# Graph diffusion, expert FFN, GRU message passing, and expert LSTM layers

A Trainium2 kernel in raw Bass, and a series of changes to it. Each change is traced through the code, then its result is given.

The kernel updates 256 node rows of width 512, held as two tiles of 128, through a diffusion layer, a routed FFN layer, an edge-message layer with a gated update and a routed LSTM layer. Weights arrive in chunks through `raw`; Scalar writes the high part into `whi`, Vector the remainder into `wlo`, and the Tensor engine adds three partial products per block in PSUM banks `B[0]` to `B[7]`. In each routed layer eight experts run in a software pipeline of gather, first product, transpose, second product and weighted sum, followed by up to three further jobs for experts with more than 128 rows. Pool supplies one-hot rows, roots and parameter loads. Every engine has its own instruction block, and hand-written semaphores such as `hi_cut`, `lo_cut`, `chunk_used` and `xt_sb` order them.

## The inputs

The reference program's inputs, by name, type and shape:

~~~text
x: float32 [256, 512]
src: int32 [4352]
dst: int32 [4352]
edge_attr_128: float32 [4352, 128]
L0_gnn_W: float32 [512, 512]
L0_gnn_b: float32 [512]
L0_gnn_diffusion_weights: float32 [4]
L0_ffn_gw1: float32 [512, 256]
L0_ffn_gb1: float32 [256]
L0_ffn_gw2: float32 [256, 8]
L0_ffn_gb2: float32 [8]
L0_ffn_we1: float32 [8, 512, 1024]
L0_ffn_be1: float32 [8, 1024]
L0_ffn_we2: float32 [8, 1024, 512]
L0_ffn_be2: float32 [8, 512]
L1_gnn_W1: float32 [512, 640]
L1_gnn_b1: float32 [512]
L1_gnn_W2: float32 [512, 512]
L1_gnn_b2: float32 [512]
L1_gnn_W_ih: float32 [1536, 512]
L1_gnn_W_hh: float32 [1536, 512]
L1_gnn_b_ih: float32 [1536]
L1_gnn_b_hh: float32 [1536]
L1_gnn_gamma: float32 [512]
L1_gnn_beta: float32 [512]
L1_gnn_run_mean: float32 [512]
L1_gnn_run_var: float32 [512]
L1_ffn_router_w: float32 [512, 8]
L1_ffn_router_b: float32 [8]
L1_ffn_Wi: float32 [8, 512, 2048]
L1_ffn_Wh: float32 [8, 512, 2048]
L1_ffn_b: float32 [8, 2048]
L1_ffn_Wo: float32 [8, 512, 512]
L1_ffn_bo: float32 [8, 512]
~~~

## The kernel

This version passes the check below. Parts that the changes do not touch are left out, as marked.

~~~python
import numpy as np
import concourse.bass as bass
from concourse import mybir
from contextlib import ExitStack
P = 128
T = 256
NT = T // P
D = 512
KB = D // P
E = 8
MORE = 2 * T // (P + 1)
EDGES = 4352
ET = EDGES // P
C = 512
EPS = 1e-5
RAW = 4
SPL = 4
HOT0 = 16
GRP = 4
NG = -(-ET // GRP)
HOT1 = 5
GATH = 5
SUMS = 2
MSG = 3
EAHEAD = 3
EBANKS = 4
FFN_IN, FFN_OUT = 2, 2
LSTM_IN, LSTM_OUT = 3, 1
# ... lines 29 to 36 left out
FFN_ORDER = moe_order("ffn", FFN_IN, FFN_OUT)
LSTM_ORDER = moe_order("lstm", LSTM_IN, LSTM_OUT)
EC = FFN_IN + FFN_OUT
GNN_ORDER = [("gnn", "W1")] + [("gnn", "Whh", g) for g in range(3)] + [("gnn", "W2")] \
    + [("gnn", "Wih", g) for g in range(3)]
ORDER = [("L0", "W")] + FFN_ORDER + GNN_ORDER + LSTM_ORDER
CHUNK = {key: n for n, key in enumerate(ORDER)}
# ... lines 44 to 46 left out
STORE = [("L0", "W")] + moe_store("ffn", FFN_IN) + GNN_ORDER + moe_store("lstm", LSTM_IN)
PLACE = {key: n for n, key in enumerate(STORE)}
def build(nc, A, out, node_rows):
    f32, f32r, bf16, i32, u32 = (mybir.dt.float32, mybir.dt.float32r, mybir.dt.bfloat16,
                                 mybir.dt.int32, mybir.dt.uint32)
    ALU = mybir.AluOpType
    ACT = mybir.ActivationFunctionType
    AX = mybir.AxisListType.X
    ctx = ExitStack()
    with ctx:
        def sb(name, shape, dt=f32, stack=ctx):
            return stack.enter_context(nc.sbuf_tensor(name, shape, dt))
        def sem(name):
            return ctx.enter_context(nc.semaphore(name))
# ... lines 61 to 101 left out
        with ExitStack() as st:
# ... lines 103 to 108 left out
            hT_lo = sb("hT_lo", [P, 2 * KB, P], f32r, st)
            y_hi = sb("y_hi", [P, D], f32r, st)
            y_lo = sb("y_lo", [P, D], f32r, st)
            G = sb("G", [P, 2, NT, P], f32r, st)
            GT = sb("GT", [P, 3, T], f32r, st)
            wslot = sb("wslot", [P, 3], f32, st)
            sel_v = sb("sel_v", [2 * E, E, P], f32, st)
            sel_a = sb("sel_a", [2 * E, E, P], f32, st)
            sel = sb("sel", [2 * E, E, P], f32r, st)
            b_hi = sb("b_hi", [2 * E, 3 * C], f32r, st)
            b_rows = sb("b_rows", [2 * E, 3 * C], f32r, st)
            alpha = sb("alpha", [2 * E, 1], f32, st)
            hid = sb("hid", [P, 2, T], f32, st)
# ... lines 122 to 187 left out
        B = [ctx.enter_context(nc.psum_tensor(f"bank{i}", [P, C], f32)) for i in range(8)]
        def quarters(bank):
            return bank[:, :].rearrange("p (k t) -> p k t", k=KB)
# ... lines 191 to 217 left out
        def further_jobs(eng, number, before, job):
            def run_from(e):
                if e + 1 == E + MORE:
                    job(e, False)
                    return
                with eng.If(number > e + 1 - E):
                    job(e, True)
                    run_from(e + 1)
                with eng.If(number < e + 2 - E):
                    job(e, False)
            with eng.If(number > 0):
                before(True)
                run_from(E)
            with eng.If(number < 1):
                before(False)
        def both_tiles(eng, n, first_tile, value, chunk):
            if n == 0:
                eng.wait_ge(first_tile, value)
            else:
                eng.wait_ge(chunk_used, chunk + 1)
# ... lines 238 to 262 left out
            def chunk(self, kind, e, c):
                if e >= E:
                    return self.end + EC * (e - E) + (c if kind == "in" else self.n_in + c)
                return self.base + self.at[(self.tag, kind, e, c)]
# ... lines 267 to 270 left out
            def last_in(self, e):
                return self.chunk("in", e, self.n_in - 1)
            def last_out(self, e):
                return self.chunk("out", e, self.n_out - 1)
# ... lines 275 to 341 left out
        def _(pool):
# ... lines 343 to 350 left out
            def root(layer):
                pool.wait_ge(var_ok, layer + 1)
                pool.tensor_tensor(rstd[:, :], var_eps[:, :], minus_half[:, :], ALU.pow).then_inc(rstd_ok, 1)
# ... lines 354 to 384 left out
            pool.iota(g1_it[:, :, :], [[0, 3], [0, P]], base=0, channel_multiplier=1,
                      allow_small_or_imprecise_dtypes=True).then_inc(gate["par"], 1)
            for n in range(NT):
                pool.wait_ge(g1["a_sb"], n + 1)
                pool.dma_start(node_rows[n * P:(n + 1) * P, :], A_sb[:, n, :]).then_inc(g1["a_out"], 16)
            def hot(t):
                if t >= HOT1:
                    pool.wait_ge(g1["sum_ps"], t - HOT1 + 1)
                pool.tensor_scalar(onehot[:, t % HOT1, :], iota_t[:, :], dst_f[:, t:t + 1], None,
                                   ALU.is_equal).then_inc(g1["hot_even"], 1)
# ... lines 395 to 404 left out
            for n in range(NT):
                bn_link(pool.tensor_tensor(x[:, n, :], x[:, n, :], g2b[:, :], ALU.add))
                pool.tensor_tensor(x[:, n, :], x[:, n, :], xn[:, n, :], ALU.add).then_inc(g1["x_base"], 1)
            root(3)
            pool.iota(sel_v[:, :, :], [[-1, E], [0, P]], base=0, channel_multiplier=1,
                      allow_small_or_imprecise_dtypes=True).then_inc(gate["par"], 1)
            moe_params(A["lstm_b"], A["L1_ffn_bo"])
        @block.scalar
        def _(act):
            def cut_hi(n):
                act.wait_ge(raw_in[n % RAW], 16 * (n // RAW + 1))
                if n >= SPL:
                    act.wait_ge(chunk_used, n - SPL + 1)
                act.activation(whi[n % SPL][:, :, :], raw[n % RAW][:, :, :], ACT.Copy).then_inc(hi_cut, 1)
            def more_hi(run, q):
                act.wait_ge(run.more_in[(q - run.end) % RAW], 16 * ((q - run.end) // RAW + 1))
                act.wait_ge(*run.used(q - SPL))
                act.activation(whi[q % SPL][:, :, :], raw[q % RAW][:, :, :], ACT.Copy)\
                   .then_inc(run.more_hi, 1)
            done = [0]
            def cut_to(n):
                while done[0] < n:
                    cut_hi(done[0])
                    done[0] += 1
            def xT_copy(layer, dst):
                for n in range(NT):
                    act.wait_ge(xt_ps, NT * layer + n + 1)
                    act.activation(dst[:, n, :, :], quarters(B[5 - n]), ACT.Copy).then_inc(xt_sb, 1)
            def experts(run):
                def cuts(upto):
                    cut_to(min(upto, run.base + len(run.order)))
                def xe(e):
                    act.wait_ge(run.gather_ps, e + 1)
                    act.activation(xe_hi[:, :, :], quarters(B[6]), ACT.Copy).then_inc(run.xe_cut, 1)
                def outputs(e):
                    act.wait_ge(*run.used(run.last_out(e)))
                    act.wait_ge(run.gt_sb, e + 1)
                    act.activation(y_hi[:, :], B[7][:, :], ACT.Copy,
                                   scale=wslot[:, e % 3:e % 3 + 1]).then_inc(run.y_cut, 1)
                def turned(e):
                    for b in range(run.banks_h):
                        act.wait_ge(run.hT_ps, run.banks_h * e + b + 1)
                        act.activation(hT_hi[:, KB * b:KB * b + KB, :], quarters(B[5 - b]),
                                       ACT.Copy).then_inc(run.hT_hi, 1)
                def results(e):
                    if run.layer == 0:
                        for c in range(2):
                            act.wait_ge(*run.used(run.chunk("in", e, c)))
                            act.activation(act3[:, c, :], B[2 + c][:, :], ACT.Gelu).then_inc(run.h_ok, 1)
                        return
                    for c, f in ((0, ACT.Sigmoid), (1, ACT.Tanh), (2, ACT.Sigmoid)):
                        act.wait_ge(*run.used(run.chunk("in", e, c)))
                        act.activation(act3[:, c, :], B[2 + c][:, :], f).then_inc(run.gates, 1)
                        if e + 1 < E and c < 2:
                            cuts(run.chunk("in", e, c) + SPL + 1)
                    act.wait_ge(run.h_ok, 2 * e + 1)
                    act.activation(act3[:, 1, :], act3[:, 0, :], ACT.Tanh).then_inc(run.gates, 1)
                def more_cuts(first, upto):
                    for q in range(max(first, run.end), upto):
                        more_hi(run, q)
# ... lines 465 to 478 left out
                        number = act.value_load(more_i[run.layer][0:1, 0:1], min_val=0, max_val=MORE)
                        with act.If(number > 0):
                            xe(E)
                    cuts(run.last_in(step) + SPL + 1)
                outputs(E - 2)
                turned(E - 1)
                def before(followed):
                    if followed:
                        more_cuts(run.end, run.last_out(E - 2) + SPL + 1)
                    outputs(E - 1)
                def job(e, followed):
                    more_cuts(run.last_out(E - 2) + SPL + 1 if e == E else run.chunk("out", e, 0),
                              run.last_out(e) + 1)
                    results(e)
                    if followed:
                        xe(e + 1)
                    turned(e)
                    if followed:
                        more_cuts(run.chunk("in", e + 1, 0), run.last_in(e + 1) + 1)
                    outputs(e)
                further_jobs(act, number, before, job)
            cut_to(1)
            for n in range(NT):
                act.wait_ge(xt_ps, n + 1)
                act.activation(g0_xT_hi[:, n, :, :], quarters(B[5 - n]), ACT.Copy).then_inc(g0["xT_hi"], 1)
            cut_to(2)
            for i in range(3):
# ... lines 506 to 516 left out
            def gating(nth):
                act.wait_ge(xn_ok, NT * (2 * nth - 1) + NT)
                xT_copy(2 * nth - 1, xnT)
                cut_to(SPL if nth == 1 else CHUNK[LSTM_ORDER[0]] + SPL)
                act.activation(xn_hi[:, :, :], xn[:, :, :], ACT.Copy).then_inc(gate["xn_cut"], 1)
                act.wait_ge(par1, PAR1[nth - 1])
                n = 2 * C if nth == 1 else 3 * C
                act.activation(b_hi[:, 0:n], b_raw[:, 0:n], ACT.Copy).then_inc(gate["xn_cut"], 1)
                if nth == 1:
                    for b in range(2):
                        act.wait_ge(gate["hid_ps"], b + 1)
                        act.activation(hid[:, b, :], B[2 + b][:, 0:T],
                                       ACT.Relu, bias=gb1[:, b:b + 1]).then_inc(gate["hid_sb"], 1)
                    act.wait_ge(gate["shift"], 1)
                    act.activation(pr[:, :, :], lg[:, :, :], ACT.Exp).then_inc(gate["exp"], 1)
                act.wait_ge(gate["d"], nth)
                act.activation(tw[:, :, 1], tw[:, :, 0], ACT.Exp).then_inc(gate["dexp"], 1)
# ... lines 534 to 562 left out
            for t in range(ET):
                act.wait_ge(g1["mp"], t + 1)
                if t >= MSG:
                    act.wait_ge(g1["sum_ps"], t - MSG + 1)
                act.activation(m_hi[:, t % MSG, :], mp[:, t % SUMS, :], ACT.Relu).then_inc(g1["m_hi"], 1)
                if t % GRP == 1 and t // GRP + 1 < NG and t >= GRP:
                    ea_cut(t // GRP + 1)
            for n in range(NT):
                act.wait_ge(g1["s1T_ps"], n + 1)
                act.activation(aT_hi[:, n, :, :], quarters(B[6 + n]), ACT.Copy).then_inc(g1["aT"], 1)
            cut_to(first + 2 * SPL - 1)
            for n in range(NT):
                gh_copy(2, n)
            cut_to(first + 2 * SPL)
            for n in range(NT):
                act.wait_ge(g1["aggT_ps"], n + 1)
                act.activation(aT_hi[:, n, :, :], quarters(B[6 + n]), ACT.Copy).then_inc(g1["aT"], 1)
            cut_to(first + 2 * SPL + 1)
            for n in range(NT):
                for g in range(2):
                    act.wait_ge(g1["rz_in"], 2 * n + g + 1)
                    act.activation(rz[:, n, g, :], rz[:, n, g, :], ACT.Sigmoid).then_inc(g1["rz"], 1)
                act.wait_ge(g1["n_in"], n + 1)
                act.activation(rz[:, n, 2, :], rz[:, n, 2, :], ACT.Tanh).then_inc(g1["n"], 1)
            cut_to(first + 2 * SPL + 3)
            gating(2)
            experts(lstm)
        @block.vector
        def _(dve):
            link = Chain(dve, dve_chain)
            def cut_lo(n):
                dve.wait_ge(hi_cut, n + 1)
                dve.tensor_tensor(wlo[n % SPL][:, :, :], raw[n % RAW][:, :, :],
                                  whi[n % SPL][:, :, :].bitcast(f32), ALU.subtract).then_inc(lo_cut, 1)
            def more_lo(run, q):
                dve.wait_ge(run.more_hi, q - run.end + 1)
                dve.tensor_tensor(wlo[q % SPL][:, :, :], raw[q % RAW][:, :, :],
                                  whi[q % SPL][:, :, :].bitcast(f32), ALU.subtract).then_inc(run.more_lo, 1)
            done = [0]
            def cut_to(n):
                while done[0] < n:
                    cut_lo(done[0])
                    done[0] += 1
            def layernorm(layer):
                for n in range(1 if layer == 3 else 0, NT):
                    ins = dve.bn_stats(stats[:, n, :], x[:, n, :])
                link(ins)
                for n in range(NT):
                    ins = dve.bn_aggr(mv[:, n, :], stats[:, n, :])
                link(ins)
                dve.tensor_scalar(var_eps[:, :], mv[:, :, 1], EPS, None, ALU.add).then_inc(var_ok, 1)
                dve.wait_ge(rstd_ok, layer + 1)
                for n in range(NT):
                    dve.tensor_scalar(xn[:, n, :], x[:, n, :], mv[:, n, 0:1], rstd[:, n:n + 1],
                                      ALU.subtract, ALU.mult).then_inc(xn_ok, 1)
# ... lines 618 to 661 left out
            for n in range(NT):
                dve.scalar_tensor_tensor(out=g0_adj[:, n, :], in0=g0_sum[:, n, :], scalar=1.0,
                                         in1=eye2[:, n, :], op0=ALU.min, op1=ALU.add).then_inc(g0["adj"], 1)
            dve.wait_ge(g0["adj"], NT)
            link(dve.tensor_reduce(g0_rs[:, :], g0_adj[:, :, :].bitcast(f32), AX, ALU.add))
# ... lines 667 to 669 left out
            for i in range(3):
                for n in range(NT):
                    dve.wait_ge(g0["ps"], NT * i + n + 1)
                    dve.scalar_tensor_tensor(out=g0_cur[:, n, :], in0=B[diffusion_bank(i, n)][:, :],
                                             scalar=g0_rinv[:, n:n + 1], in1=g0_wh[:, i, n, :],
                                             op0=ALU.mult, op1=ALU.add).then_inc(g0["cur"], 1)
                    if i < 2:
                        dve.wait_ge(g0["cut"], NT * (i + 1) + n + 1)
                        dve.tensor_tensor(g0_lo[:, n, :], g0_cur[:, n, :], g0_hi[:, n, :].bitcast(f32),
                                          ALU.subtract).then_inc(g0["lo"], 1)
                    else:
                        dve.wait_ge(g0["cur"], NT * 3 + n + 1)
# ... lines 682 to 686 left out
                    cut_to(2 + i)
            dve.drain().then_inc(layer_done, 1)
            def gating(nth):
                layernorm(2 * nth - 1)
                dve.tensor_scalar(tri[:, 0:P], iota_t[:, 0:P], node_id[:, 0:1], None, ALU.is_gt)
                dve.memset(tri[:, P:T], 1.0)
                cut_to(SPL if nth == 1 else CHUNK[LSTM_ORDER[0]] + 3)
                dve.wait_ge(gate["xn_cut"], 2 * nth - 1)
                dve.tensor_tensor(xn_lo[:, :, :], xn[:, :, :], xn_hi[:, :, :].bitcast(f32), ALU.subtract)
                dve.wait_ge(par1, PAR1[0])
                dve.wait_ge(gate["lg_ps"], nth)
                ps = B[6][:, 0:NT * E].rearrange("p (n e) -> p n e", n=NT)
                dst = lg if nth == 1 else pr
# ... lines 700 to 715 left out
                link(ins)
                dve.tensor_tensor(tw[:, :, 0], top[:, :, 1], top[:, :, 0], ALU.subtract).then_inc(gate["d"], 1)
                link(dve.tensor_copy(topf[:, :, :], topi[:, :, :]))
                link(dve.tensor_tensor(oh[:, :, :, :],
# ... lines 720 to 726 left out
                link(dve.tensor_scalar(tw[:, :, 2], tw[:, :, 1], 1.0, None, ALU.add))
                link(dve.reciprocal(tw[:, :, 2], tw[:, :, 2]))
                link(dve.tensor_tensor(tw[:, :, 3], tw[:, :, 1], tw[:, :, 2], ALU.mult))
                link(dve.tensor_tensor(oh[:, :, :, :], oh[:, :, :, :],
                                       tw[:, :, 2:4].unsqueeze(3).to_broadcast([P, NT, 2, E]), ALU.mult))
                link(dve.tensor_tensor(comb[:, :, :], oh[:, :, 0, :], oh[:, :, 1, :], ALU.add))
                dve.wait_ge(gate["pos_ps"], nth)
                ps = B[6][:, 32:32 + NT * E].rearrange("p (n e) -> p n e", n=NT)
                link(dve.tensor_tensor(posm[:, :, :], ps, penal[:, :, :], ALU.add))
                dve.tensor_scalar(over[:, :], B[6][:, 64:64 + E], float(P), None, ALU.is_gt).then_inc(gate["route"], 1)
            def bias_rows(nth):
                dve.wait_ge(gate["par"], 1 if nth == 1 else 3)
                link(dve.tensor_scalar(sel_a[:, :, :], sel_v[:, :, :], 0.0, None, ALU.is_equal))
# ... lines 740 to 744 left out
                dve.scalar_tensor_tensor(out=b_rows[:, 0:n], in0=b_hi[:, 0:n].bitcast(f32),
                                         scalar=alpha[:, 0:1], in1=b_raw[:, 0:n],
                                         op0=ALU.mult, op1=ALU.add).then_inc(gate["rows"], 1)
            def more_experts(nth):
                dve.wait_ge(gate["route"], nth)
# ... lines 750 to 758 left out
            def experts(run):
                more_link = Chain(dve, more_chain[run.layer])
                def cuts(upto):
                    cut_to(min(upto, run.base + len(run.order)))
# ... lines 763 to 769 left out
                    ins.then_inc(run.g_built, 1)
                def xe(e):
                    dve.wait_ge(run.xe_cut, 2 * e + 1)
                    dve.tensor_tensor(xe_lo[:, :, :], quarters(B[6]), xe_hi[:, :, :].bitcast(f32),
                                      ALU.subtract).then_inc(run.xe_cut, 1)
                    dve.wait_ge(run.turn_ps, e + 1)
                    dve.tensor_copy(GT[:, e % 3, :], B[5][:, 0:T])
                    dve.tensor_copy(wslot[:, e % 3:e % 3 + 1], B[5][:, T:T + 1]).then_inc(run.gt_sb, 1)
                def outputs(e):
                    dve.wait_ge(run.y_cut, 2 * e + 1)
                    dve.wait_ge(run.gt_sb, e + 1)
                    dve.scalar_tensor_tensor(out=y_lo[:, :], in0=B[7][:, :], scalar=wslot[:, e % 3:e % 3 + 1],
                                             in1=y_hi[:, :].bitcast(f32), op0=ALU.mult,
                                             op1=ALU.subtract).then_inc(run.y_cut, 1)
                def turned(e):
                    for b in range(run.banks_h):
                        dve.wait_ge(run.hT_hi, run.banks_h * e + b + 1)
                        dve.tensor_tensor(hT_lo[:, KB * b:KB * b + KB, :], quarters(B[5 - b]),
                                          hT_hi[:, KB * b:KB * b + KB, :].bitcast(f32),
                                          ALU.subtract).then_inc(run.hT_lo, 1)
                def results(e):
                    if run.layer == 1:
                        if e + 1 < E:
                            cuts(run.chunk("in", e, 0) + SPL + 1)
                        dve.wait_ge(run.gates, 4 * e + 2)
                        dve.tensor_tensor(act3[:, 0, :], act3[:, 0, :], act3[:, 1, :], ALU.mult)\
                           .then_inc(run.h_ok, 1)
                        if e + 1 < E:
                            cuts(run.chunk("in", e, 1) + SPL + 1)
                        dve.wait_ge(run.gates, 4 * e + 4)
                        dve.tensor_tensor(act3[:, 2, :], act3[:, 2, :], act3[:, 1, :], ALU.mult)\
                           .then_inc(run.h_ok, 1)
                def more_cuts(first, upto):
                    for q in range(max(first, run.end), upto):
                        more_lo(run, q)
                def prepare(e):
                    job = e - E
                    for n in range(NT):
                        for i, table in enumerate((posm, comb)):
                            ins = dve.tensor_tensor(prod[:, NT * i + n, :], table[:, n, :],
                                                    picked[:, job, :], ALU.mult)
                    more_link(ins)
                    more_link(dve.tensor_reduce(more_pc[:, job, :], prod[:, :, :], AX, ALU.add))
                    expert = ids[0:2 * E, 1 + job:2 + job]
                    dve.tensor_scalar(sel_m[:, 0, :], sel_v[:, 0, :], expert, None, ALU.is_equal)
                    more_link(dve.tensor_scalar(sel_m[:, 1, :], sel_v[:, 0, :], float(E), expert,
                                                ALU.subtract, ALU.is_equal))
                    more_link(dve.tensor_tensor(sel_more[:, job, :], sel_m[:, 0, :], sel_m[:, 1, :], ALU.max))
                    build_g(e)
                build_g(0)
# ... lines 820 to 844 left out
                    cuts(run.last_in(step) + SPL + 1)
                    if run.layer == 0 and step == 3:
                        dve.wait_ge(g1["bn"], 2)
                        dve.reciprocal(g2v[:, :], g2v[:, :]).then_inc(g1["bn"], 1)
                outputs(E - 2)
                turned(E - 1)
                def before(followed):
                    if followed:
                        more_cuts(run.end, run.last_out(E - 2) + SPL + 1)
                    outputs(E - 1)
                    if not followed:
                        dve.wait_ge(run.sum_ps, E)
                def job(e, followed):
                    if followed:
                        prepare(e + 1)
                    more_cuts(run.last_out(E - 2) + SPL + 1 if e == E else run.chunk("out", e, 0),
                              run.last_out(e) + 1)
                    results(e)
                    if followed:
                        xe(e + 1)
                    turned(e)
                    if followed:
                        more_cuts(run.chunk("in", e + 1, 0), run.last_in(e + 1) + 1)
                    outputs(e)
                    if not followed:
                        dve.wait_ge(run.sum_ps, e + 1)
                further_jobs(dve, number, before, job)
                for n in range(NT):
                    ins = dve.tensor_tensor(x[:, n, :], x[:, n, :], B[n][:, :], ALU.add)
                link(ins)
            def comb_turned(nth):
                dve.wait_ge(gate["combT"], 2 * nth - 1)
                dve.tensor_copy(combT[:, :], B[7][0:E, 0:T]).then_inc(gate["combT"], 1)
            gating(1)
            experts(ffn)
            dve.drain().then_inc(layer_done, 1)
            layernorm(2)
            first = CHUNK[("gnn", "W1")]
            cut_to(first + 1)
            dve.wait_ge(xt_sb, 3 * NT)
            for n in range(NT):
                dve.tensor_tensor(g1_xT_lo[:, n, :, :], quarters(B[5 - n]),
                                  g1_xT_hi[:, n, :, :].bitcast(f32), ALU.subtract).then_inc(xt_sb, 1)
            cut_to(first + 2)
            dve.wait_ge(gate["par"], 2)
            link(dve.tensor_scalar(galpha[:, :], node_id[0:4, 0:1], 2.0, -1.0, ALU.is_ge, ALU.mult))
            for i, row in ((2, 0.0), (1, 1.0)):
                link(dve.tensor_scalar(g1_t[:, i, :], g1_it[:, i, :], row, None, ALU.is_equal))
                link(dve.scalar_tensor_tensor(out=gsel[:, i, :], in0=g1_it[:, i, :], scalar=row + 2.0,
                                              in1=g1_t[:, i, :], op0=ALU.is_equal, op1=ALU.max))
            dve.tensor_scalar(gsel[:, 0, :], g1_it[:, 0, :], 0.0, None, ALU.is_ge).then_inc(g1["gsel"], 1)
            dve.wait_ge(par2, 16 * 7)
            for n in range(NT):
                both_tiles(dve, n, g1["a_ps"], 1, CHUNK[("gnn", "W1")])
                dve.tensor_tensor(A_sb[:, n, :], B[2 + n][:, :], b1[:, :], ALU.add).then_inc(g1["a_sb"], 1)
            dve.wait_ge(g1["rows"], 1)
            dve.scalar_tensor_tensor(out=gb_rows[:, :], in0=gb_rows[:, :].bitcast(f32),
# ... lines 902 to 939 left out
            m_cut(ET - 1)
            dve.wait_ge(g1["sum_ps"], ET)
            for n in range(NT):
                dve.tensor_copy(S1[:, n, :], B[n][:, :]).then_inc(g1["s1"], 1)
            for n in range(NT):
                dve.wait_ge(g1["aT"], NT)
                dve.tensor_tensor(aT_lo[:, n, :, :], quarters(B[6 + n]),
                                  aT_hi[:, n, :, :].bitcast(f32), ALU.subtract).then_inc(g1["aT"], 1)
            cut_to(first + 2 * SPL - 1)
            for n in range(NT):
# ... lines 950 to 953 left out
            for n in range(NT):
                dve.wait_ge(g1["aT"], 3 * NT)
                dve.tensor_tensor(aT_lo[:, n, :, :], quarters(B[6 + n]),
                                  aT_hi[:, n, :, :].bitcast(f32), ALU.subtract).then_inc(g1["aT"], 1)
            cut_to(first + 2 * SPL)
            for n in range(NT):
                for g in range(2):
                    both_tiles(dve, n, g1["gi_ps"], g + 1, CHUNK[("gnn", "Wih", g)])
                    dve.tensor_tensor(rz[:, n, g, :], B[2 * g + n][:, :], gh[:, n, g, :], ALU.add)\
                       .then_inc(g1["rz_in"], 1)
                    if n == 0 and g == 0:
                        cut_to(first + 2 * SPL + 1)
                dve.wait_ge(g1["rz"], 2 * n + 1)
                dve.wait_ge(g1["gh_sb"], 2 * NT + n + 1)
                link(dve.tensor_tensor(rz[:, n, 0, :], rz[:, n, 0, :], gh[:, n, 2, :], ALU.mult))
                dve.wait_ge(g1["rz"], 2 * n + 2)
                dve.wait_ge(g1["x_base"], n + 1)
                link(dve.tensor_tensor(gh[:, n, 0, :], rz[:, n, 1, :], xn[:, n, :], ALU.mult))
# ... lines 972 to 975 left out
                both_tiles(dve, n, g1["gi_ps"], 3, CHUNK[("gnn", "Wih", 2)])
                dve.tensor_tensor(rz[:, n, 2, :], rz[:, n, 0, :], B[4 + n][:, :], ALU.add)\
                   .then_inc(g1["n_in"], 1)
                dve.wait_ge(g1["n"], n + 1)
                link(dve.tensor_tensor(rz[:, n, 2, :], rz[:, n, 2, :], gh[:, n, 1, :], ALU.mult))
                link(dve.tensor_tensor(x[:, n, :], x[:, n, :], rz[:, n, 2, :], ALU.subtract))
                if n == 0:
                    dve.bn_stats(stats[:, n, :], x[:, n, :])
            dve.drain().then_inc(layer_done, 1)
            gating(2)
            experts(lstm)
            dve.drain().then_inc(layer_done, 1)
        @block.tensor
        def _(pe):
            def mm3(ps, xh, xl, wh, wl, first, last):
                pe.matmul(ps, xh, wh, start=first, stop=False)
                pe.matmul(ps, xh, wl, start=False, stop=False)
                return pe.matmul(ps, xl, wh, start=False, stop=last)
            def product(ps, xh, xl, w, blocks, lo_ready, first, last):
                for k in range(KB):
                    pe.matmul(ps, xh[:, blocks + k, :], whi[w % SPL][:, k, :], start=first and k == 0, stop=False)
                    pe.matmul(ps, xh[:, blocks + k, :], wlo[w % SPL][:, k, :], start=False, stop=False)
                if lo_ready:
                    pe.wait_ge(*lo_ready)
                for k in range(KB):
                    ins = pe.matmul(ps, xl[:, blocks + k, :], whi[w % SPL][:, k, :], start=False,
                                    stop=last and k == KB - 1)
                return ins
            def has_chunk(n):
                pe.wait_ge(lo_cut, n + 1)
# ... lines 1006 to 1050 left out
            def gating(nth):
                turn_x(2 * nth - 1)
                pe.wait_ge(par1, PAR1[0])
                pe.wait_ge(xt_sb, NT * 2 if nth == 1 else 5 * NT)
                if nth == 1:
                    for b in range(2):
                        for k in range(KB):
                            ins = pe.matmul(B[2 + b][:, 0:T].rearrange("p (n t) -> p n t", n=NT),
                                            gw1[:, k, b * P:(b + 1) * P], xnT[:, :, k, :],
                                            start=k == 0, stop=k == KB - 1)
                        ins.then_inc(gate["hid_ps"], 1)
                    pe.wait_ge(gate["hid_sb"], 2)
                for n in range(NT):
                    for k in range(2 if nth == 1 else KB):
                        lhs = hid[:, k, n * P:(n + 1) * P] if nth == 1 else xnT[:, n, k, :]
                        rhs = gw2[:, k, :] if nth == 1 else rw[:, k, :]
                        ins = pe.matmul(B[6][:, n * E:(n + 1) * E], lhs, rhs, start=k == 0,
                                        stop=k == (2 if nth == 1 else KB) - 1)
                ins.then_inc(gate["lg_ps"], 1)
                pe.wait_ge(gate["mask"], nth)
                pe.matmul(B[6][:, 32:32 + E], tri[:, 0:P], mask[:, 0, :], start=True, stop=True)
                pe.matmul(B[6][:, 32 + E:32 + 2 * E], tri[:, P:T], mask[:, 0, :], start=True, stop=False)
                pe.matmul(B[6][:, 32 + E:32 + 2 * E], tri[:, 0:P], mask[:, 1, :], start=False, stop=True)
                pe.matmul(B[6][:, 64:64 + E], tri[:, P:T], mask[:, 0, :], start=True, stop=False)
                pe.matmul(B[6][:, 64:64 + E], tri[:, P:T], mask[:, 1, :], start=False, stop=True)\
                  .then_inc(gate["pos_ps"], 1)
            def turn_comb(nth):
# ... lines 1078 to 1080 left out
                ins.then_inc(gate["combT"], 1)
            def biases(nth):
                pe.wait_ge(gate["combT"], 2 * nth)
                for n in range(NT):
                    pe.matmul(B[n][:, :], combT[:, n * P:(n + 1) * P], b_out[:, :], start=True, stop=False,
                              skip_group_check=True)
            def experts(run):
                def gather(e):
                    pe.wait_ge(run.g_built, e + 1)
                    if e >= 1:
                        pe.wait_ge(run.xe_cut, 2 * e)
                        pe.wait_ge(run.gt_sb, e)
                        if e >= 2:
                            pe.wait_ge(run.hT_lo, run.banks_h * (e - 1))
                    for k in range(KB):
                        for n in range(NT):
                            pe.matmul(quarters(B[6])[:, k, :], xn_hi[:, n, k * P:(k + 1) * P],
                                      G[:, e % 2, n, :], start=n == 0, stop=False)
                            ins = pe.matmul(quarters(B[6])[:, k, :], xn_lo[:, n, k * P:(k + 1) * P],
                                            G[:, e % 2, n, :], start=False, stop=n == NT - 1)
                    ins.then_inc(run.gather_ps, 1)
                    for n in range(NT):
                        pe.transpose(B[5][:, n * P:(n + 1) * P], G[:, e % 2, n, :].bitcast(f32), ident)
                    for n in range(NT):
                        weight = comb[:, n, e:e + 1] if e < E else more_pc[:, e - E, NT + n:NT + n + 1]
                        ins = pe.matmul(B[5][:, T:T + 1], G[:, e % 2, n, :].bitcast(f32),
                                        weight, start=n == 0, stop=n == NT - 1)
                    ins.then_inc(run.turn_ps, 1)
                def first_product(e):
                    pe.wait_ge(run.xe_cut, 2 * e + 1)
                    for c in range(run.n_in):
                        if e >= 1 and c == 0:
                            pe.wait_ge(run.h_ok, 2 * e)
                        q = run.chunk("in", e, c)
                        pe.wait_ge(*run.lo(q))
                        rows = sel[:, e, :] if e < E else sel_more[:, e - E, :]
                        product(B[2 + c][:, :], xe_hi, xe_lo, q, 0, (run.xe_cut, 2 * e + 2), True, False)
                        if e == 0 and c == 0:
                            pe.wait_ge(gate["rows"], run.layer + 1)
                        ins = pe.matmul(B[2 + c][:, :], rows, b_rows[:, c * C:(c + 1) * C],
                                        start=False, stop=True)
                        ins.then_inc(run.used(q)[0], 1)
                def weighted_sum(e):
                    pe.wait_ge(run.y_cut, 2 * e + 2)
                    pe.wait_ge(run.gt_sb, e + 1)
                    for n in range(NT):
                        lhs = GT[:, e % 3, n * P:(n + 1) * P]
                        pe.matmul(B[n][:, :], lhs, y_hi[:, :], start=False, stop=False,
                                  skip_group_check=True)
                        ins = pe.matmul(B[n][:, :], lhs, y_lo[:, :], start=False,
                                        stop=e >= E - 1, skip_group_check=True)
                    ins.then_inc(run.sum_ps, 1)
                def second_product(e):
                    pe.wait_ge(run.hT_hi, run.banks_h * (e + 1))
                    if e >= 1:
                        pe.wait_ge(run.y_cut, 2 * e)
                    for c in range(run.n_out):
                        q = run.chunk("out", e, c)
                        pe.wait_ge(*run.lo(q))
                        ins = product(B[7][:, :], hT_hi, hT_lo, q, c * KB, (run.hT_lo, run.banks_h * e + c + 1),
                                      c == 0, c == run.n_out - 1)
                        ins.then_inc(run.used(q)[0], 1)
                def turn_h(e, gathered):
                    pe.wait_ge(run.h_ok, 2 * (e + 1))
                    pe.wait_ge(run.gt_sb, gathered)
                    for b in range(run.banks_h):
                        for k in range(KB):
                            h = act3[:, b if run.layer == 0 else 2, k * P:(k + 1) * P]
                            ins = pe.transpose(quarters(B[5 - b])[:, k, :], h, ident)
                        ins.then_inc(run.hT_ps, 1)
                gather(0)
                turn_comb(run.layer + 1)
                for step in range(E):
                    first_product(step)
                    if step >= 2:
                        weighted_sum(step - 2)
                    if step + 1 < E:
                        gather(step + 1)
                        if step == 0:
                            biases(run.layer + 1)
                    else:
                        pe.wait_ge(gate["more"], run.layer + 1)
                        number = pe.value_load(more_i[run.layer][0:1, 0:1], min_val=0, max_val=MORE)
                        with pe.If(number > 0):
                            gather(E)
                    if step >= 1:
                        second_product(step - 1)
                    if step == E - 1:
                        with pe.If(number > 0):
                            pe.wait_ge(run.gt_sb, E + 1)
                    turn_h(step, min(step + 2, E))
                weighted_sum(E - 2)
                second_product(E - 1)
                def before(followed):
                    if followed:
                        first_product(E)
                    weighted_sum(E - 1)
                def job(e, followed):
                    if followed:
                        gather(e + 1)
                        pe.wait_ge(run.gt_sb, e + 2)
                    turn_h(e, e + 1)
                    second_product(e)
                    if followed:
                        first_product(e + 1)
                    weighted_sum(e)
                further_jobs(pe, number, before, job)
            pe.wait_ge(layer_done, 1)
            gating(1)
            experts(ffn)
            pe.wait_ge(layer_done, 2)
            turn_x(2)
            q = CHUNK[("gnn", "W1")]
            has_chunk(q)
            for n in range(NT):
                pe.wait_ge(xt_sb, 2 * NT + n + 1)
                ins = product(B[2 + n][:, :], g1_xT_hi[:, n, :, :], g1_xT_lo[:, n, :, :], q, 0,
                              (xt_sb, 3 * NT + n + 1), True, True)
                ins.then_inc(g1["a_ps"] if n == 0 else chunk_used, 1)
            pe.wait_ge(g1["gsel"], 1)
            def whh(g, n):
                q = CHUNK[("gnn", "Whh", g)]
                has_chunk(q)
                ps = B[(6, 2, 4)[g] + n]
                if g == 1:
                    pe.wait_ge(g1["a_sb"], n + 1)
                for k in range(KB):
                    mm3(ps[:, :], g1_xT_hi[:, n, k, :], g1_xT_lo[:, n, k, :],
                        whi[q % SPL][:, k, :], wlo[q % SPL][:, k, :], k == 0, False)
                pe.wait_ge(g1["rows"], 2)
                ins = pe.matmul(ps[:, :], gsel[:, 0 if g < 2 else 1, :], gb_rows[:, g * D:(g + 1) * D],
                                start=False, stop=True)
                ins.then_inc(g1["gh_ps"] if n == 0 else chunk_used, 1)
# ... lines 1214 to 1228 left out
            def edge_sum(t):
                pe.wait_ge(g1["m_lo"], t + 1)
                pe.wait_ge(g1["hot_odd"] if t % 2 else g1["hot_even"], t // 2 + 1)
                for n in range(NT):
                    lhs = onehot[:, t % HOT1, n * P:(n + 1) * P]
                    pe.matmul(B[n][:, :], lhs, m_hi[:, t % MSG, :], start=t == 0, stop=False)
                    ins = pe.matmul(B[n][:, :], lhs, m_lo[:, t % MSG, :], start=False, stop=t == ET - 1)
                ins.then_inc(g1["sum_ps"], 1)
            for t in range(ET + EAHEAD):
                if t < ET:
# ... lines 1239 to 1243 left out
            for n in range(NT):
                pe.wait_ge(g1["s1"], n + 1)
                for k in range(KB):
                    ins = pe.transpose(quarters(B[6 + n])[:, k, :], S1[:, n, k * P:(k + 1) * P], ident)
                ins.then_inc(g1["s1T_ps"], 1)
            whh(2, 1)
            q = CHUNK[("gnn", "W2")]
            has_chunk(q)
            for n in range(NT):
                pe.wait_ge(g1["aT"], NT)
                ins = product(B[2 + n][:, :], aT_hi[:, n, :, :], aT_lo[:, n, :, :], q, 0,
                              (g1["aT"], NT + n + 1), True, True)
                ins.then_inc(g1["agg_ps"] if n == 0 else chunk_used, 1)
            for n in range(NT):
                pe.wait_ge(g1["agg"], n + 1)
                for k in range(KB):
                    ins = pe.transpose(quarters(B[6 + n])[:, k, :], agg[:, n, k * P:(k + 1) * P], ident)
                ins.then_inc(g1["aggT_ps"], 1)
            pe.wait_ge(g1["aT"], 4 * NT)
            for n in range(NT):
                for g in range(3):
# ... lines 1265 to 1277 left out
def kernel(**inputs):
# ... lines 1279 to 1284 left out
    def block(w, r, c):
        return w[r * C:(r + 1) * C, c * C:(c + 1) * C]
# ... lines 1287 to 1320 left out
    aps = {n[3:-5]: nc.dram_tensor(n, v.shape, _mybir.dt.from_np(v.dtype), kind="ExternalInput").ap()
           for n, v in arrays.items()}
    out = nc.dram_tensor("out_0_dram", (T, D), _mybir.dt.float32, kind="ExternalOutput").ap()
    node_rows = nc.dram_tensor("node_rows", (T, D), _mybir.dt.float32).ap()
# ... lines 1325 to 1328 left out
~~~

## The check

Each version is built for the chip and then run in the instruction-level simulator with its race detector on. The run must end, and the outputs must be finite and agree with the reference within bounds. A version can fail by a data race (a PSUM bank conflict among them), a semaphore race, a deadlock, NaN or inf, wrong values, a read of memory that it has not written, or a refusal by the build. The simulator fills memory that was never written with NaN and refuses most reads of bytes that still belong to an earlier tile.

## Change 1, to the kernel above

~~~diff
--- before.py
+++ after.py
@@ -848,30 +848,33 @@
                         dve.reciprocal(g2v[:, :], g2v[:, :]).then_inc(g1["bn"], 1)
                 outputs(E - 2)
                 turned(E - 1)
-                def before(followed):
-                    if followed:
-                        more_cuts(run.end, run.last_out(E - 2) + SPL + 1)
-                    outputs(E - 1)
-                    if not followed:
-                        dve.wait_ge(run.sum_ps, E)
-                def job(e, followed):
-                    if followed:
-                        prepare(e + 1)
-                    more_cuts(run.last_out(E - 2) + SPL + 1 if e == E else run.chunk("out", e, 0),
-                              run.last_out(e) + 1)
-                    results(e)
-                    if followed:
-                        xe(e + 1)
-                    turned(e)
-                    if followed:
-                        more_cuts(run.chunk("in", e + 1, 0), run.last_in(e + 1) + 1)
-                    outputs(e)
-                    if not followed:
+                with dve.If(number > 0):
+                    more_cuts(run.end, run.last_out(E - 2) + SPL + 1)
+                outputs(E - 1)
+                for e in range(E, E + MORE):
+                    if e + 1 < E + MORE:
+                        with dve.If(number > e + 1 - E):
+                            prepare(e + 1)
+                    with dve.If(number > e - E):
+                        more_cuts(run.last_out(E - 2) + SPL + 1 if e == E else run.chunk("out", e, 0),
+                                  run.last_out(e) + 1)
+                        results(e)
+                    if e + 1 < E + MORE:
+                        with dve.If(number > e + 1 - E):
+                            xe(e + 1)
+                    with dve.If(number > e - E):
+                        turned(e)
+                    if e + 1 < E + MORE:
+                        with dve.If(number > e + 1 - E):
+                            more_cuts(run.chunk("in", e + 1, 0), run.last_in(e + 1) + 1)
+                    with dve.If(number > e - E):
+                        outputs(e)
+                dve.wait_ge(run.sum_ps, E)
+                for e in range(E, E + MORE):
+                    with dve.If(number > e - E):
                         dve.wait_ge(run.sum_ps, e + 1)
-                further_jobs(dve, number, before, job)
                 for n in range(NT):
-                    ins = dve.tensor_tensor(x[:, n, :], x[:, n, :], B[n][:, :], ALU.add)
-                link(ins)
+                    link(dve.tensor_tensor(x[:, n, :], x[:, n, :], B[n][:, :], ALU.add))
             def comb_turned(nth):
                 dve.wait_ge(gate["combT"], 2 * nth - 1)
                 dve.tensor_copy(combT[:, :], B[7][0:E, 0:T]).then_inc(gate["combT"], 1)
@@ -961,8 +964,8 @@
                     both_tiles(dve, n, g1["gi_ps"], g + 1, CHUNK[("gnn", "Wih", g)])
                     dve.tensor_tensor(rz[:, n, g, :], B[2 * g + n][:, :], gh[:, n, g, :], ALU.add)\
                        .then_inc(g1["rz_in"], 1)
-                    if n == 0 and g == 0:
-                        cut_to(first + 2 * SPL + 1)
+                    if g == 0:
+                        cut_to(first + 2 * SPL + 1 + n)
                 dve.wait_ge(g1["rz"], 2 * n + 1)
                 dve.wait_ge(g1["gh_sb"], 2 * NT + n + 1)
                 link(dve.tensor_tensor(rz[:, n, 0, :], rz[:, n, 0, :], gh[:, n, 2, :], ALU.mult))
@@ -979,8 +982,6 @@
                 dve.wait_ge(g1["n"], n + 1)
                 link(dve.tensor_tensor(rz[:, n, 2, :], rz[:, n, 2, :], gh[:, n, 1, :], ALU.mult))
                 link(dve.tensor_tensor(x[:, n, :], x[:, n, :], rz[:, n, 2, :], ALU.subtract))
-                if n == 0:
-                    dve.bn_stats(stats[:, n, :], x[:, n, :])
             dve.drain().then_inc(layer_done, 1)
             gating(2)
             experts(lstm)
~~~

The change replaces Vector's nested further-job branches with successive `dve.If` blocks, links each final add into `x`, moves one LSTM weight split into the second pass of the GNN `n` loop, and drops the early `bn_stats`. Two things are to be checked: whether `hi_cut` reaches each count `cut_to` waits for without needing a later `rz_in`, and whether `stats[:, 0, :]` describes the current `x` when `layernorm(3)` aggregates it.

Scalar runs `cut_to(first + 2 * SPL + 1)` ahead of its gate loop, which leaves `hi_cut` at `first + 9`; its next call, `cut_to(first + 2 * SPL + 3)`, stands after the loop. At n = 0 Vector's new call asks for `first + 9`, which is there. At n = 1 it asks for one chunk more, and `cut_lo(first + 9)` waits for `hi_cut` at `first + 10`.

By then Vector has raised `rz_in` to 3: two adds for n = 0 and one for n = 1, g = 0. Scalar passes 3 and then waits for `2 * n + g + 1` = 4. The fourth increment is Vector's g = 1 add, queued behind `cut_lo`, and the Trainium skill's TensorE page calls both queues strict FIFO. Vector waits for Scalar's later cut, and Scalar for Vector's later add: a deadlock.

`layernorm(3)` runs `bn_stats` from n = 1, so the deleted line filled `stats[:, 0, :]` from the updated `x`. Tile 0 would be normalised by older statistics, a second fault. It lies in `gating(2)`, behind the stopped loop.

Verdict: it deadlocks.

Result: the version deadlocked.

~~~text
DeadlockException: Deadlock detected!
simulate(): machine quiescent with 11 timeline(s) still parked — deadlock:
  Core 0: ACT waits for DVE, DVE waits for ACT.
  The program has branches, so an instruction said to be still to come may never run.
  Core 0: ACT is stuck at I-1359 (Activation, kernel.py:584): g1_rz_in (Sem214) is 3 and must be >= 4. DVE I-2744 (TensorTensor, kernel.py:965) would add 1, but comes 1 instruction after I-2742, where DVE is stuck.
  Core 0: DVE is stuck at I-2742 (TensorTensor, kernel.py:595): hi_cut (Sem104) is 42 and must be >= 43. ACT I-1364 (Activation, kernel.py:418) would add 1, but comes 3 instructions after I-1359, where ACT is stuck; 30 more instructions would add to it.
[cut]
~~~

## Change 2, to the kernel above

~~~diff
--- before.py
+++ after.py
@@ -15,6 +15,8 @@
 EPS = 1e-5
 RAW = 4
 SPL = 4
+WJ = E + MORE
+TURN = P + 2 * WJ
 HOT0 = 16
 GRP = 4
 NG = -(-ET // GRP)
@@ -112,6 +114,7 @@
             G = sb("G", [P, 2, NT, P], f32r, st)
             GT = sb("GT", [P, 3, T], f32r, st)
             wslot = sb("wslot", [P, 3], f32, st)
+            turner = sb("turner", [P, NT, TURN], f32r, st)
             sel_v = sb("sel_v", [2 * E, E, P], f32, st)
             sel_a = sb("sel_a", [2 * E, E, P], f32, st)
             sel = sb("sel", [2 * E, E, P], f32r, st)
@@ -690,6 +693,8 @@
                 layernorm(2 * nth - 1)
                 dve.tensor_scalar(tri[:, 0:P], iota_t[:, 0:P], node_id[:, 0:1], None, ALU.is_gt)
                 dve.memset(tri[:, P:T], 1.0)
+                for n in range(NT):
+                    dve.tensor_copy(turner[:, n, 0:P], ident)
                 cut_to(SPL if nth == 1 else CHUNK[LSTM_ORDER[0]] + 3)
                 dve.wait_ge(gate["xn_cut"], 2 * nth - 1)
                 dve.tensor_tensor(xn_lo[:, :, :], xn[:, :, :], xn_hi[:, :, :].bitcast(f32), ALU.subtract)
@@ -730,6 +735,9 @@
                 link(dve.tensor_tensor(oh[:, :, :, :], oh[:, :, :, :],
                                        tw[:, :, 2:4].unsqueeze(3).to_broadcast([P, NT, 2, E]), ALU.mult))
                 link(dve.tensor_tensor(comb[:, :, :], oh[:, :, 0, :], oh[:, :, 1, :], ALU.add))
+                link(dve.tensor_copy(turner[:, :, P:P + E], comb[:, :, :]))
+                dve.tensor_tensor(turner[:, :, P + WJ:P + WJ + E], comb[:, :, :],
+                                  turner[:, :, P:P + E].bitcast(f32), ALU.subtract)
                 dve.wait_ge(gate["pos_ps"], nth)
                 ps = B[6][:, 32:32 + NT * E].rearrange("p (n e) -> p n e", n=NT)
                 link(dve.tensor_tensor(posm[:, :, :], ps, penal[:, :, :], ALU.add))
@@ -773,8 +781,10 @@
                     dve.tensor_tensor(xe_lo[:, :, :], quarters(B[6]), xe_hi[:, :, :].bitcast(f32),
                                       ALU.subtract).then_inc(run.xe_cut, 1)
                     dve.wait_ge(run.turn_ps, e + 1)
-                    dve.tensor_copy(GT[:, e % 3, :], B[5][:, 0:T])
-                    dve.tensor_copy(wslot[:, e % 3:e % 3 + 1], B[5][:, T:T + 1]).then_inc(run.gt_sb, 1)
+                    turned_g = B[5][:, 0:NT * TURN].rearrange("p (n c) -> p n c", n=NT)
+                    dve.tensor_copy(GT[:, e % 3, :].rearrange("p (n t) -> p n t", n=NT), turned_g[:, :, 0:P])
+                    dve.tensor_reduce(wslot[:, e % 3:e % 3 + 1], turned_g[:, :, P + e:TURN:WJ],
+                                      mybir.AxisListType.XY, ALU.add).then_inc(run.gt_sb, 1)
                 def outputs(e):
                     dve.wait_ge(run.y_cut, 2 * e + 1)
                     dve.wait_ge(run.gt_sb, e + 1)
@@ -810,6 +820,10 @@
                                                     picked[:, job, :], ALU.mult)
                     more_link(ins)
                     more_link(dve.tensor_reduce(more_pc[:, job, :], prod[:, :, :], AX, ALU.add))
+                    weight = more_pc[:, job, NT:2 * NT]
+                    more_link(dve.tensor_copy(turner[:, :, P + e], weight))
+                    dve.tensor_tensor(turner[:, :, P + WJ + e], weight, turner[:, :, P + e].bitcast(f32),
+                                      ALU.subtract)
                     expert = ids[0:2 * E, 1 + job:2 + job]
                     dve.tensor_scalar(sel_m[:, 0, :], sel_v[:, 0, :], expert, None, ALU.is_equal)
                     more_link(dve.tensor_scalar(sel_m[:, 1, :], sel_v[:, 0, :], float(E), expert,
@@ -1100,11 +1114,8 @@
                                             G[:, e % 2, n, :], start=False, stop=n == NT - 1)
                     ins.then_inc(run.gather_ps, 1)
                     for n in range(NT):
-                        pe.transpose(B[5][:, n * P:(n + 1) * P], G[:, e % 2, n, :].bitcast(f32), ident)
-                    for n in range(NT):
-                        weight = comb[:, n, e:e + 1] if e < E else more_pc[:, e - E, NT + n:NT + n + 1]
-                        ins = pe.matmul(B[5][:, T:T + 1], G[:, e % 2, n, :].bitcast(f32),
-                                        weight, start=n == 0, stop=n == NT - 1)
+                        ins = pe.matmul(B[5][:, n * TURN:(n + 1) * TURN], G[:, e % 2, n, :],
+                                        turner[:, n, :], start=True, stop=True)
                     ins.then_inc(run.turn_ps, 1)
                 def first_product(e):
                     pe.wait_ge(run.xe_cut, 2 * e + 1)
~~~

The change has one matmul per node tile, against a new buffer `turner`, both transpose `G` and pick out the slot weights, carried as two parts that Vector sums into `wslot`. Two things are to be checked: whether every column of `turner` that `gather` reads has been written by then, and whether the writes to `turner` in `prepare` are ordered against the matmuls that read it.

With E = 8 and MORE = 3, `WJ` is 11 and `TURN` is 150. `gating` writes `turner` columns 0 to 127 from `ident`, 128 to 135 from `comb`, and 139 to 146 with the remainder. Columns 136 to 138 and 147 to 149 belong to further jobs and are filled by `prepare`. Yet `gather(0)` passes `turner[:, n, :]`, all 150 columns. `prepare(9)` and `prepare(10)` are called from `job(8)` and `job(9)`, after the step loop, so at least columns 137, 138, 148 and 149 are unwritten when the first layer's `gather(0)` reads them. The check forbids such a read, and the simulator refuses it where the bytes still belong to an earlier tile.

`prepare(e + 1)` in `job(e)` ends in `build_g(e + 1)`, and `gather(e + 1)` waits for that `g_built` count, so those writes precede their use. That order comes too late for `gather(0)`.

On a chip a column of the moving operand affects only the same output column, and `xe(e)` reads only columns 0 to 127, `P + e` and `P + WJ + e`, so the stray columns would do no harm; the rule broken is the simulator's.

Verdict: it reads memory that it has not written, or goes out of bounds.

Result: the version read memory that it had not written, or went out of bounds.

~~~text
RuntimeError: Attempt to read data for sbuf tensor turner (id: 67) accessed memory that's potentially conflicting with
  - g0_cur (line 60, 
~~~

## Change 3, to the kernel above

~~~diff
--- before.py
+++ after.py
@@ -408,7 +408,6 @@
             root(3)
             pool.iota(sel_v[:, :, :], [[-1, E], [0, P]], base=0, channel_multiplier=1,
                       allow_small_or_imprecise_dtypes=True).then_inc(gate["par"], 1)
-            moe_params(A["lstm_b"], A["L1_ffn_bo"])
         @block.scalar
         def _(act):
             def cut_hi(n):
@@ -482,21 +481,24 @@
                     cuts(run.last_in(step) + SPL + 1)
                 outputs(E - 2)
                 turned(E - 1)
-                def before(followed):
-                    if followed:
-                        more_cuts(run.end, run.last_out(E - 2) + SPL + 1)
-                    outputs(E - 1)
-                def job(e, followed):
-                    more_cuts(run.last_out(E - 2) + SPL + 1 if e == E else run.chunk("out", e, 0),
-                              run.last_out(e) + 1)
-                    results(e)
-                    if followed:
-                        xe(e + 1)
-                    turned(e)
-                    if followed:
-                        more_cuts(run.chunk("in", e + 1, 0), run.last_in(e + 1) + 1)
-                    outputs(e)
-                further_jobs(act, number, before, job)
+                with act.If(number > 0):
+                    more_cuts(run.end, run.last_out(E - 2) + SPL + 1)
+                outputs(E - 1)
+                for e in range(E, E + MORE):
+                    with act.If(number > e - E):
+                        more_cuts(run.last_out(E - 2) + SPL + 1 if e == E else run.chunk("out", e, 0),
+                                  run.last_out(e) + 1)
+                        results(e)
+                    if e + 1 < E + MORE:
+                        with act.If(number > e + 1 - E):
+                            xe(e + 1)
+                    with act.If(number > e - E):
+                        turned(e)
+                    if e + 1 < E + MORE:
+                        with act.If(number > e + 1 - E):
+                            more_cuts(run.chunk("in", e + 1, 0), run.last_in(e + 1) + 1)
+                    with act.If(number > e - E):
+                        outputs(e)
             cut_to(1)
             for n in range(NT):
                 act.wait_ge(xt_ps, n + 1)
@@ -582,6 +584,8 @@
                 for g in range(2):
                     act.wait_ge(g1["rz_in"], 2 * n + g + 1)
                     act.activation(rz[:, n, g, :], rz[:, n, g, :], ACT.Sigmoid).then_inc(g1["rz"], 1)
+                    if n == 1 and g == 0:
+                        cut_to(first + 2 * SPL + 2)
                 act.wait_ge(g1["n_in"], n + 1)
                 act.activation(rz[:, n, 2, :], rz[:, n, 2, :], ACT.Tanh).then_inc(g1["n"], 1)
             cut_to(first + 2 * SPL + 3)
~~~

The change flattens Scalar's further-job branches into successive `act.If` blocks, adds a `cut_to` inside the GNN gate loop, and removes Pool's closing `moe_params` call. Two things are to be checked: whether the added `cut_to` waits only on `chunk_used` and `raw_in` counts reachable at that point, and whether `par1` reaches `PAR1[1]` with the second expert layer's parameters loaded before `gating(2)` uses them.

At n = 1, g = 0 Scalar has cut `first + 9` chunks, so `cut_to(first + 2 * SPL + 2)` adds only `cut_hi(first + 9)`. It waits for `chunk_used` at `first + 6`, which Vector's `both_tiles` awaited before the add that made `rz_in` 3, and Scalar has just waited for that 3. Its `raw` slot last held chunk `first + 5`, already split by Vector's `cut_to(first + 2 * SPL - 1)` and used. This place holds.

In `gating(2)` Scalar runs `act.wait_ge(par1, PAR1[nth - 1])`, that is `PAR1[1]`, and then copies `3 * C` columns of `b_raw` into `b_hi`. That wait holds the copy until the LSTM biases have landed, and the deleted call is the one handed `A["lstm_b"]` and `A["L1_ffn_bo"]`. Pool's block now ends at the `sel_v` iota, so those loads are never issued and `par1` stays below `PAR1[1]`.

Scalar stops there, ahead of the Exp into `tw[:, :, 1]` that gives `gate["dexp"]` its second count. Vector, which needs those weights, cannot finish `gating(2)`, so `build_g(0)` for the LSTM is not reached, and the Tensor engine's `gather(0)` waits for `g_built` forever: a deadlock.

Verdict: it deadlocks.

Result: the version deadlocked.

~~~text
DeadlockException: Deadlock detected!
simulate(): machine quiescent with 51 timeline(s) still parked — deadlock:
  core 0 I-1370: parked on SemWait { wait: SyncWait { sync_type: semaphore, id: 111, ant_name: Some("par1"), wait_mode: sem_ge_imm, wait_value: Some(192), wait_reg: None }, receive_overhead_ns: 8 }
  core 0 I-1372: parked on DeviceAcquire { device: Engine { engine: Activation, component: WAIT_STAGE }, role: OTHER, parts: DeviceParts { mask: 65535, mode: 0 } }
  core 0 I-1374: parked on DeviceAcquire { device: Engine { engine: Activation, component: WAIT_STAGE }, role: OTHER, parts: DeviceParts { mask: 65535, mode: 0 } }
  core 0 I-1376: parked on DeviceAcquire { device: Engine { engine: Activation, component: WAIT_STAGE }, role: OTHER, parts: DeviceParts { mask: 65535, mode: 0 } }
[cut]
~~~

## Change 4, to the kernel above

~~~diff
--- before.py
+++ after.py
@@ -1191,11 +1191,12 @@
             pe.wait_ge(layer_done, 2)
             turn_x(2)
             q = CHUNK[("gnn", "W1")]
+            pe.wait_ge(xt_sb, 4 * NT)
             has_chunk(q)
             for n in range(NT):
-                pe.wait_ge(xt_sb, 2 * NT + n + 1)
-                ins = product(B[2 + n][:, :], g1_xT_hi[:, n, :, :], g1_xT_lo[:, n, :, :], q, 0,
-                              (xt_sb, 3 * NT + n + 1), True, True)
+                for k in range(KB):
+                    ins = mm3(B[2 + n][:, :], g1_xT_hi[:, n, k, :], g1_xT_lo[:, n, k, :],
+                              whi[q % SPL][:, k, :], wlo[q % SPL][:, k, :], k == 0, k == KB - 1)
                 ins.then_inc(g1["a_ps"] if n == 0 else chunk_used, 1)
             pe.wait_ge(g1["gsel"], 1)
             def whh(g, n):
@@ -1247,12 +1248,13 @@
                     ins = pe.transpose(quarters(B[6 + n])[:, k, :], S1[:, n, k * P:(k + 1) * P], ident)
                 ins.then_inc(g1["s1T_ps"], 1)
             whh(2, 1)
+            pe.wait_ge(g1["aT"], 2 * NT)
             q = CHUNK[("gnn", "W2")]
             has_chunk(q)
             for n in range(NT):
-                pe.wait_ge(g1["aT"], NT)
-                ins = product(B[2 + n][:, :], aT_hi[:, n, :, :], aT_lo[:, n, :, :], q, 0,
-                              (g1["aT"], NT + n + 1), True, True)
+                for k in range(KB):
+                    ins = mm3(B[2 + n][:, :], aT_hi[:, n, k, :], aT_lo[:, n, k, :],
+                              whi[q % SPL][:, k, :], wlo[q % SPL][:, k, :], k == 0, k == KB - 1)
                 ins.then_inc(g1["agg_ps"] if n == 0 else chunk_used, 1)
             for n in range(NT):
                 pe.wait_ge(g1["agg"], n + 1)
~~~

The change computes the `W1` and `W2` products with `mm3` per block, after one wait for both tiles' high and low parts, in place of `product` with per-tile waits. Two things are to be checked: whether `xt_sb` and `aT` can reach `4 * NT` and `2 * NT` without anything these products signal, and whether the `mm3` flags start each `B[2 + n]` sum exactly once.

For W1, Vector waits for `xt_sb` at `3 * NT` = 6, then issues two subtracts that each add 1, with no wait between them; its wait on `a_ps` comes further down, in `both_tiles`. The removed `product` held tile 0's signal until `xt_sb` was 7, so 7 never needed `a_ps`, and the next subtract makes 8. For W2, Scalar's two copies follow `s1T_ps`, signalled ahead of `whh(2, 1)`, and make `aT` 2; Vector waits for 2 and adds two. Scalar's next increments wait for `aggT_ps`, which follows the W2 product, so 4 means exactly these four. Both counts are at least every count the removed lines awaited.

`mm3` gets `k == 0` as first and `k == KB - 1` as last. Each bank receives twelve matmuls, with `start` only on the first and `stop` only on the twelfth, over the same high-high, high-low and low-high terms. `B[2]` and `B[3]` are separate banks, so neither start clears the other's bits. The Trainium skill's TensorE page has matmuls complete in program order, so the increment on the last `ins` covers all twelve.

Verdict: it passes the check.

Result: the version passed the check.
